# A change to a kernel

A Trainium2 kernel in raw Bass. Each change is traced through the code before it is run; then its result is given, and at the end why.

## The inputs

From the reference program:

~~~python
kernel_name = 'mk_decoder_postln_d1_seqx_r4_3af257'
~~~

The reference program's inputs, by name, type and shape:

~~~text
x: float32 [8, 256, 512]
ctx_2048: float32 [8, 256, 512]
L0_attn_cond: float32 [2, 128, 512]
L0_attn_Wq: float32 [512, 512]
L0_attn_bq: float32 [512]
L0_attn_Wkv: float32 [512, 1024]
L0_attn_bkv: float32 [1024]
L0_attn_Wp: float32 [512, 512]
L0_attn_bp: float32 [512]
L0_xattn_ln_w: float32 [512]
L0_xattn_ln_b: float32 [512]
L0_xattn_wq: float32 [2048, 512]
L0_xattn_wq_scale: float32 []
L0_xattn_q_in_scale: float32 [512]
L0_xattn_wqx: float32 [2048, 512]
L0_xattn_wqx_scale: float32 []
L0_xattn_qx_in_scale: float32 [512]
L0_xattn_wk: float32 [1024, 512]
L0_xattn_wk_scale: float32 []
L0_xattn_k_in_scale: float32 [512]
L0_xattn_wv: float32 [1024, 512]
L0_xattn_wv_scale: float32 []
L0_xattn_v_in_scale: float32 [512]
L0_xattn_w_kv_x: float32 [2048, 512]
L0_xattn_qln_w: float32 [128]
L0_xattn_qln_b: float32 [128]
L0_xattn_kln_w: float32 [128]
L0_xattn_kln_b: float32 [128]
L0_xattn_qxln_w: float32 [128]
L0_xattn_qxln_b: float32 [128]
L0_xattn_kxln_w: float32 [128]
L0_xattn_kxln_b: float32 [128]
L0_xattn_wproj: float32 [512, 4096]
L0_xattn_proj_w_scale: float32 []
L0_xattn_proj_in_scale: float32 []
L0_xattn_proj_smooth: float32 [4096]
L0_ffn_ln1_w: float32 [512]
L0_ffn_ln2_w: float32 [512]
L0_ffn_Wq: float32 [512, 512]
L0_ffn_Wk: float32 [512, 512]
L0_ffn_Wv: float32 [512, 512]
L0_ffn_Wo: float32 [512, 512]
L0_ffn_A: float32 [512, 16]
L0_ffn_B: float32 [16, 2048]
L0_ffn_W_in_base: float32 [2048, 512]
L0_ffn_W_up_base: float32 [2048, 512]
L0_ffn_W_down: float32 [512, 2048]
~~~

## The kernel

This version passes the check below. Parts that the changes do not touch are left out, as marked.

~~~python
from contextlib import ExitStack
import concourse.bass as bass
from concourse import mybir
F32 = mybir.dt.float32
F32R = mybir.dt.float32r
BF16 = mybir.dt.bfloat16
U16 = mybir.dt.uint16
ALU = mybir.AluOpType
ACT = mybir.ActivationFunctionType
AX = mybir.AxisListType
P = 128
D = 512
KB = D // P
TOK = 2048
TILES = TOK // P
NB, SEQ = 8, 256
KEYS = 256
HEADS1, HD1 = 16, 32
GROUPS, HPG, HD2 = 8, 2, 128
CATB = 2 * GROUPS * HPG
# ... lines 21 to 24 left out
def wait(eng, sem, value):
    if isinstance(value, int) and value <= 0:
        return
    eng.wait_ge(sem, value)
class Line:
    def __init__(self, eng, sem, per=0):
        self.eng, self.sem, self.per, self.base, self.k = eng, sem, per, 0, 0
    def at(self, n):
        assert self.k in (0, self.per), (self.k, self.per)
        self.base, self.k = n * self.per, 0
    def __call__(self, ins):
        ins.then_inc(self.sem, 1)
        self.k += 1
    def settle(self):
        self.eng.wait_ge(self.sem, self.base + self.k)
    def end(self):
        assert self.k == self.per, (self.k, self.per)
def f32(ap):
    return ap.bitcast(F32)
# ... lines 44 to 63 left out
def kv_stage(nc, m, kT, v_int, wp_hi, wp_lo, wq_hi, wq_lo, A):
    with ExitStack() as ctx:
# ... lines 66 to 144 left out
        def _(dve):
            line = Line(dve, dve_line)
# ... lines 147 to 149 left out
            line(nc.vector.tensor_tensor(wq_lo[:, :, :], wq[:, :, :], f32(wq_hi[:, :, :]), ALU.subtract))
# ... lines 151 to 165 left out
            line(nc.vector.tensor_scalar(kh, kh, MAGIC, MAGIC, ALU.add, ALU.subtract))
# ... lines 167 to 171 left out
            for a in range(3):
# ... lines 173 to 176 left out
                if a < 2:
                    for j in range(2):
                        kj = k_f[:, j, :].rearrange("p (h d) -> p h d", d=HD1)
                        line(nc.vector.tensor_tensor(kj, kj, k_part[:, j, :, a, :], ALU.subtract))
# ... lines 181 to 197 left out
            line(nc.vector.tensor_scalar(v_f[:, :, :], v_f[:, :, :], MAGIC, 127.0, ALU.subtract, ALU.min))
# ... lines 199 to 203 left out
            for f in range(KB):
                line(nc.vector.scalar_tensor_tensor(wp_lo[:, f, :], wp[:, f, :], v_fs[:, f:f + 1],
                                                    f32(wp_hi[:, f, :]), ALU.mult, ALU.subtract))
            line.settle()
def stage1(nc, A, x_sum):
    HG = HEADS1 // 2
    SCALE = 1.0 / HD1 ** 0.5
    with ExitStack() as outer:
# ... lines 212 to 244 left out
        pT_ps = [m.ps(f"pT_ps{i}", [P, 2, 2, 2 * P], BF16) for i in range(2)]
# ... lines 246 to 252 left out
        pT_done, pT_ready, pv_done = m.sem("pT_done"), m.sem("pT_ready"), m.sem("pv_done")
        o_ready, oT_done, oT_hi_ready, oT_ready = m.sem("o_ready"), m.sem("oT_done"), m.sem("oT_hi_ready"), m.sem("oT_ready")
        out_proj, y_ready, y_out = m.sem("out_proj"), m.sem("y_ready"), m.sem("y_out")
        head_line, tail_line, pool_line = m.sem("head_line"), m.sem("tail_line"), m.sem("pool_line")
        pool_go = m.sem("pool_go")
        block = ctx.enter_context(nc.Block())
        def tiles(eng, body):
            body(0)
            with eng.Fori(1, TILES - 1) as t:
                body(t)
            body(TILES - 1)
        @block.sync
        def _(sp):
# ... lines 266 to 268 left out
            def body(t):
                wait(sp, xT_split, t)
                sp.dma_start(xT[:, :, :], xT_d[:, :, bass.ds(t * P, P)]).then_inc(xT_in, 16)
                if not (isinstance(t, int) and t == 0):
                    sp.wait_ge(y_ready, t)
                    sp.dma_start(x_sum[bass.ds(t * P - P, P), :], y[:, :]).then_inc(y_out, 16)
                sp.dma_start(xrow[:, :], A["x"][bass.ds(t * P, P), :]).then_inc(row_in, 16)
            tiles(sp, body)
# ... lines 277 to 280 left out
        def _(pool):
            identity(nc, pool, ident[:, :], ident_ready, 0)
            identity(nc, pool, ident_f[:, :], ident_ready, 2)
            def body(t):
                pool.wait_ge(xT_in, 16 * t + 16)
                wait(pool, q_proj, t)
                pool.sem_inc(pool_go, 1)
                nc.gpsimd.tensor_scalar(xT_hi[:, :, :], xT[:, :, :], 1.0, None, ALU.mult).then_inc(pool_line, 1)
                pool.wait_ge(pool_line, t + 1)
                nc.gpsimd.tensor_tensor(xT_lo[:, :, :], xT[:, :, :], f32(xT_hi[:, :, :]), ALU.subtract
                                        ).then_inc(xT_split, 1)
            tiles(pool, body)
        @block.tensor
        def _(pe):
            def project(t):
                pe.wait_ge(xT_split, t + 1)
                wait(pe, y_ready, t - 1 if isinstance(t, int) else t - 1)
                for k in range(KB):
                    for n, (a, b) in enumerate(((xT_hi, wq_hi), (xT_hi, wq_lo), (xT_lo, wq_hi))):
                        last = nc.tensor.matmul(qp_ps[:, :], a[:, k, :], b[:, k, :], start=(k == 0 and n == 0),
                                                stop=(k == KB - 1 and n == 2))
                last.then_inc(q_proj, 1)
# ... lines 303 to 318 left out
            def transpose_p(t, g):
                pe.wait_ge(rounded, t * HG + g + 1)
                wait(pe, pT_ready, t * HG + g - 1)
                for i in range(2):
                    for kt in range(2):
                        last = nc.tensor.transpose(pT_ps[g % 2][:, i, kt, 0:P], p_q[:, g % 2, i, kt * P:(kt + 1) * P],
                                                   ident[:, :])
                last.then_inc(pT_done, 1)
            def weigh(t, g):
                pe.wait_ge(pT_ready, t * HG + g + 1)
                if g == 0:
                    wait(pe, o_ready, t)
                for i in range(2):
                    h = 2 * g + i
                    for kt in range(2):
                        last = nc.tensor.matmul(o_ps[:, h * HD1:(h + 1) * HD1], pT[:, g % 2, i, kt, :],
                                                v_int[:, kt, h * HD1:(h + 1) * HD1], start=(kt == 0), stop=(kt == 1))
                last.then_inc(pv_done, 1)
            def body(t):
                last_tile = isinstance(t, int) and t == TILES - 1
                score(t, 0)
                score(t, 1)
                for g in range(HG):
                    transpose_p(t, g)
                    if g:
                        weigh(t, g - 1)
                    if g + 2 < HG:
                        score(t, g + 2)
                    if g == 3 and not last_tile:
                        project(t + 1)
                    if g == 6 and not last_tile:
                        transpose_q(t + 1)
                weigh(t, HG - 1)
                pe.wait_ge(o_ready, t + 1)
                if not last_tile:
                    pe.wait_ge(qT_ready, t + 2)
                for k in range(KB):
                    last = nc.tensor.transpose(oT_ps[:, k * P:(k + 1) * P], o_f[:, k * P:(k + 1) * P], ident_f[:, :])
                last.then_inc(oT_done, 1)
                pe.wait_ge(oT_ready, t + 1)
                if not last_tile:
                    pe.wait_ge(q_read, t + 2)
                for k in range(KB):
                    for n, (a, b) in enumerate(((oT_hi, wp_hi), (oT_hi, wp_lo), (oT_lo, wp_hi))):
                        last = nc.tensor.matmul(qp_ps[:, :], a[:, k, :], b[:, k, :], start=(k == 0 and n == 0),
                                                stop=(k == KB - 1 and n == 2))
                last.then_inc(out_proj, 1)
            pe.wait_ge(ident_ready, 4)
            project(0)
            transpose_q(0)
            tiles(pe, body)
        @block.scalar
        def _(act):
# ... lines 372 to 375 left out
            def copy_p(t, g):
                act.wait_ge(pT_done, t * HG + g + 1)
                wait(act, pv_done, t * HG + g - 1)
                nc.scalar.copy(pT[:, g % 2, :, :, :].rearrange("p i k c -> p (i k) c"),
                               pT_ps[g % 2][:, :, :, 0:P].rearrange("p i k c -> p (i k) c")).then_inc(pT_ready, 1)
            def body(t):
                last_tile = isinstance(t, int) and t == TILES - 1
                par = t % 2
                for g in range(HG):
                    act.wait_ge(nmax_ready, t * HG + g + 1)
                    wait(act, rounded, t * HG + g - 1)
                    for i in range(2):
                        h = 2 * g + i
                        last = nc.scalar.activation(e_f[:, g % 2, i, :], s_ps[g % 2][:, i, :], ACT.Exp,
                                                    bias=nmax[:, h:h + 1], scale=q_s[:, par, h:h + 1]
                                                    if isinstance(par, int) else q_s[:, bass.ds(par, 1), h],
                                                    accum_out=den[:, h:h + 1])
                    last.then_inc(exped, 1)
                    if g:
                        copy_p(t, g - 1)
                copy_p(t, HG - 1)
                if not last_tile:
                    copy_q(t + 1)
                act.wait_ge(oT_done, t + 1)
                wait(act, out_proj, t)
                nc.scalar.copy(oT_hi[:, :, :].rearrange("p k c -> p (k c)"), oT_ps).then_inc(oT_hi_ready, 1)
            copy_q(0)
            tiles(act, body)
        @block.vector
        def _(dve):
            head = Line(dve, head_line, 8)
            tail = Line(dve, tail_line, 3 * HG + 1)
            def quantise_q(t):
                head.at(t)
                q3 = q_f[:, :].rearrange("p (h d) -> p h d", d=HD1)
                par = t % 2
                qs = q_s[:, par, :] if isinstance(par, int) else q_s[:, bass.ds(par, 1), :].rearrange("p a h -> p (a h)")
# ... lines 413 to 415 left out
                head(nc.vector.tensor_reduce(q_am[:, :], q3, axis=AX.X, op=ALU.max, apply_absolute_value=True))
                head.settle()
                head(nc.vector.tensor_scalar(q_t[:, :], q_am[:, :], SCALE / 127.0, 1e-8, ALU.mult, ALU.max))
                head.settle()
                head(nc.vector.tensor_scalar(qs, q_t[:, :], 1.0, None, ALU.mult))
                head(nc.vector.reciprocal(q_r[:, :], q_t[:, :]))
                head.settle()
                head(nc.vector.tensor_scalar(q_r[:, :], q_r[:, :], SCALE, None, ALU.mult))
                head.settle()
                head(nc.vector.tensor_tensor(q3, q3, q_r[:, :].unsqueeze(2).to_broadcast([P, HEADS1, HD1]), ALU.mult))
                head.settle()
                head(nc.vector.tensor_scalar(q_f[:, :], q_f[:, :], MAGIC, MAGIC, ALU.add, ALU.subtract))
                head.settle()
                head(nc.vector.tensor_scalar(q_rep[:, :, 0, :], q3, 127.0, -127.0, ALU.min, ALU.max))
                head.settle()
                nc.vector.tensor_copy(q_rep[:, :, 1:3, :],
                                      q_rep[:, :, 0:1, :].to_broadcast([P, HEADS1, 2, HD1])).then_inc(q_int, 1)
            def maximum(t, g):
                par = t % 2
                qs = (q_s[:, par, 2 * g:2 * g + 2] if isinstance(par, int)
# ... lines 436 to 442 left out
            def body(t):
                last_tile = isinstance(t, int) and t == TILES - 1
                tail.at(t)
                maximum(t, 0)
                for g in range(HG):
# ... lines 448 to 453 left out
                    nc.vector.tensor_scalar(p_q[:, g % 2, :, :], e_m[:, :, :], MAGIC, 255.0, ALU.subtract, ALU.min
# ... lines 455 to 466 left out
                nc.vector.tensor_tensor(oT_lo[:, :, :].rearrange("p k c -> p (k c)"), oT_ps,
                                        f32(oT_hi[:, :, :]).rearrange("p k c -> p (k c)"), ALU.subtract
# ... lines 469 to 477 left out
            tiles(dve, body)
def norm_stage(nc, stage, src, dst):
    G, EPS = 4, 1e-5
    N = TILES // G
    with ExitStack() as ctx:
# ... lines 483 to 521 left out
        def _(dve):
            for n in range(N):
# ... lines 524 to 534 left out
                for j in range(G):
                    i = n * G + j
                    last = nc.vector.tensor_scalar(y[n % 2][:, j, :], x[n % 2][:, j, :], mv[:, i, 0:1],
                                                   rstd[:, i:i + 1], ALU.subtract, ALU.mult)
# ... lines 539 to 545 left out
def prepare(nc, stage, x_d, cols_d, kinds, xq, ctx_d, c_hi, c_lo):
    EPS, J = 1e-5, TG // P
    K = len(kinds)
    with ExitStack() as ctx:
# ... lines 550 to 569 left out
        craw = m.sb("craw", [P, KB, TG]) if c_hi is not None else None
        @block.sync
        def _(sp):
            sp.dma_start(cols[:, :, :], cols_d).then_inc(consts, 16)
            for n in range(NTG):
# ... lines 575 to 577 left out
                if c_hi is not None:
# ... lines 579 to 584 left out
        def _(pool):
# ... lines 586 to 588 left out
            for n in range(NTG):
# ... lines 590 to 593 left out
                if c_hi is not None:
# ... lines 595 to 598 left out
                    nc.gpsimd.tensor_tensor(c_lo[:, :, s], craw[:, :, :], f32(c_hi[:, :, s]), ALU.subtract
# ... lines 600 to 624 left out
        def _(dve):
            line = Line(dve, line_sem)
            dve.wait_ge(consts, 16)
            line(nc.vector.reciprocal(rsc[:, :, :], cols[:, 2:6, :]))
            for n in range(NTG):
# ... lines 630 to 640 left out
                for j in range(J):
                    last = nc.vector.tensor_scalar(x[:, j, :], x[:, j, :], mv[:, j, 0:1], rstd[:, j:j + 1],
                                                   ALU.subtract, ALU.mult)
                last.then_inc(normed, 1)
                for k in range(KB):
                    u = n * KB + k
                    dve.wait_ge(lnT_ready, u + 1)
                    for i, kind in enumerate(kinds):
# ... lines 649 to 661 left out
                        last = nc.vector.tensor_tensor(xq[i][:, k, n * TG:(n + 1) * TG], t[:, :], c[:, :], ALU.subtract)
# ... lines 663 to 666 left out
def attend(nc, stage, A, w_d, sc_d, lncols_d, rsmooth_d, blk0, xq, c_hi, c_lo, cat_d):
    cross = c_hi is not None
    QW, KV = HPG * HD2, HD2
    WC = QW + 2 * KV
    J = SEQ // P
# ... lines 672 to 674 left out
    units = GROUPS * NB
    with ExitStack() as ctx:
# ... lines 677 to 682 left out
        rsm, rsmr = m.sb("rsm", [P, GROUPS * HPG]), m.sb("rsmr", [P, GROUPS * HPG])
# ... lines 684 to 694 left out
        pT_hi, pT_lo = m.sb("pT_hi", [P, 2, 4, P], F32R), m.sb("pT_lo", [P, 2, 4, P], F32R)
# ... lines 696 to 698 left out
        cat = m.sb("cat", [P, HPG, SEQ], BF16)
        pp_ps = m.ps("pp_ps", [P, J, WC])
        t_ps = m.ps("t_ps", [P, HPG * SEQ])
        s_ps = m.ps("s_ps", [P, 4, KEYS])
        pT_ps = m.ps("pT_ps", [P, 2, 4, P])
        o_ps = m.ps("o_ps", [P, HPG, SEQ])
        names = ("consts w_in w_split ident_ready projected v_hi_ready mv_ready rstd_ready normed qkT_done qkf_ready "
                 "qk_hi_ready qk_split scored nmax_ready exped rden_ready p_ready pT_done pT_hi_ready pT_ready weighed clipped "
                 "cat_ready cat_out w_hi_ready head_line tail_line y_sum scales_ready dve_go max_ready")
        S = {n: m.sem(n) for n in names.split()}
        (consts, w_in, w_split, ident_ready, projected, v_hi_ready, mv_ready, rstd_ready, normed, qkT_done, qkf_ready,
         qk_hi_ready, qk_split, scored, nmax_ready, exped, rden_ready, p_ready, pT_done, pT_hi_ready, pT_ready, weighed, clipped,
         cat_ready, cat_out, w_hi_ready, head_line, tail_line, y_sum, scales_ready, dve_go, max_ready) = S.values()
# ... lines 712 to 727 stand in the diff
                    part[:, bass.ds(par, 1), k, c0:c1].rearrange("p a c -> p (a c)"))
        def ahead(g, b, n, by):
            if isinstance(n, int) and not 0 <= n + by < units:
                return None
            b += by
            return (g + b // NB if b // NB else g), b % NB, n + by
        @block.sync
        def _(sp):
            w_v = w_d.rearrange("g (k p) n -> g p k n", p=P)
            def load_w(g):
                wait(sp, w_split, KB * g)
                if isinstance(g, int):
                    sp.dma_start(w_raw[:, :, :], w_v[g]).then_inc(w_in, 16)
                else:
                    sp.dma_start(w_raw[:, :, :], w_v[bass.ds(g, 1)].rearrange("a p k n -> p (a k) n")).then_inc(w_in, 16)
            sp.dma_start(wsc[:, :, :], sc_d).then_inc(consts, 16)
            sp.dma_start(lnc[:, :], lncols_d).then_inc(consts, 16)
            sp.dma_start(rsmr[:, :], rsmooth_d).then_inc(consts, 16)
            load_w(0)
            def body(g, b, n):
                if b == 1 and not (isinstance(g, int) and g == GROUPS - 1):
                    load_w(g + 1)
                sp.wait_ge(cat_ready, n + 1)
                blk = blk0 + g * HPG
# ... lines 752 to 771 stand in the diff
                            last = nc.tensor.matmul(pp_ps[:, j, QW:WC], c[:, k, tok], weights(w, g, k, QW, WC),
                                                    start=(k == 0 and y == 0), stop=(k == KB - 1 and y == 2))
                last.then_inc(projected, 1)
            def transpose_qk(g, b, n, kind):
                if kind == 0:
                    pe.wait_ge(normed, J * n + J)
                    wait(pe, qkf_ready, 2 * n)
                else:
                    pe.wait_ge(qkf_ready, 2 * n + 1)
                blocks = range(4) if kind == 0 else range(4, 6)
                for i in blocks:
                    c = (i - blocks[0]) * P
                    last = nc.tensor.transpose(t_ps[:, c:c + P], qk_n[:, i, :], ident[:, :])
# ... lines 785 to 794 left out
            def transpose_p(n):
                pe.wait_ge(p_ready, n + 1)
                wait(pe, pT_ready, n)
                for kt in range(2):
                    for i in range(4):
                        last = nc.tensor.transpose(pT_ps[:, kt, i, :], p_n[:, i, kt * P:(kt + 1) * P], ident[:, :])
                    last.then_inc(pT_done, 1)
            def weigh(g, b, n):
                pe.wait_ge(pT_ready, n + 1)
                wait(pe, clipped, n)
                for kt in range(2):
                    for a, (v, p) in enumerate(((v_hi, pT_hi), (v_hi, pT_lo), (v_lo, pT_hi))):
                        last = nc.tensor.matmul(o_ps[:, :, :].rearrange("p h t -> p (h t)"), v[:, b % NV, kt, :],
                                                p[:, kt, :, :].rearrange("p i c -> p (i c)"),
                                                start=(kt == 0 and a == 0), stop=(kt == 1 and a == 2))
                last.then_inc(weighed, 1)
# ... lines 811 to 826 stand in the diff
                project(0, 0, 0, j)
            for kind in range(2):
                transpose_qk(0, 0, 0, kind)
            for j in range(J):
                project(0, 1, 1, j)
            rotate(pe, body)
            weigh(GROUPS - 1, NB - 1, units - 1)
        @block.scalar
        def _(act):
            def values(g, b, n, j):
                act.wait_ge(projected, J * n + j + 1)
                nc.scalar.copy(v_hi[:, b % NV, j, :], pp_ps[:, j, QW + KV:WC]).then_inc(v_hi_ready, 1)
            def affine(g, b, n, kind):
                cols = QKC[kind]
                act.wait_ge(qkT_done, 2 * n + kind + 1)
                wait(act, qk_split, 2 * n - 1 + kind)
                nc.scalar.activation(qk_f[:, cols], t_ps[:, 0:cols.stop - cols.start], ACT.Identity,
                                     bias=lnc[:, 2 * kind + 1:2 * kind + 2], scale=lnc[:, 2 * kind:2 * kind + 1]
                                     ).then_inc(qkf_ready, 1)
                act.wait_ge(qkf_ready, 2 * n + kind + 1)
                wait(act, scored, n)
                nc.scalar.copy(qk_hi[:, cols], qk_f[:, cols]).then_inc(qk_hi_ready, 1)
            def normalise_p(n, heads):
                for i in heads:
                    last = nc.scalar.mul(p_n[:, i, :], e_f[:, i, :], rden[:, i:i + 1])
                return last
            def weights_hi(g, k):
                if k == 0:
                    act.wait_ge(w_in, 16 * g + 16)
                for i, c0, c1 in KINDS:
                    last = nc.scalar.mul(weights(w_hi, g, k, c0, c1), w_raw[:, k, c0:c1], wsum[:, i, k:k + 1])
                if cross:
                    last = nc.scalar.copy(weights(w_hi, g, k, QW, WC), w_raw[:, k, QW:WC])
                last.then_inc(w_hi_ready, 1)
            def body(g, b, n):
                after, second, k = ahead(g, b, n, 1), ahead(g, b, n, 2), next_weights(g, b)
                act.wait_ge(nmax_ready, n + 1)
                for i in range(4):
# ... lines 865 to 888 stand in the diff
                weights_hi(0, k)
            for j in range(J):
                values(0, 0, 0, j)
            for kind in range(2):
                affine(0, 0, 0, kind)
            for j in range(J):
                values(0, 1, 1, j)
            rotate(act, body)
        @block.gpsimd
        def _(pool):
            identity(nc, pool, ident[:, :], ident_ready, 0)
            nc.gpsimd.memset(half[:, :], -0.5).then_inc(ident_ready, 1)
            pool.wait_ge(ident_ready, 3)
            def inverse_deviation(g, b, n, j):
                pool.wait_ge(mv_ready, J * n + j + 1)
                nc.gpsimd.tensor_tensor(rstd[:, j, :], ve[:, j, :], half[:, :], ALU.pow).then_inc(rstd_ready, 1)
            def split(g, b, n, kind):
                cols = QKC[kind]
                pool.wait_ge(qk_hi_ready, 2 * n + kind + 1)
                nc.gpsimd.tensor_tensor(qk_lo[:, cols], qk_f[:, cols], f32(qk_hi[:, cols]), ALU.subtract).then_inc(qk_split, 1)
            def add_power(g, b, n):
                pool.wait_ge(clipped, n + 1)
                nc.gpsimd.tensor_tensor(yt[:, :, :], yb[:, :, :], rc[:, :, :], ALU.add).then_inc(y_sum, 1)
            def round_output(g, b, n):
                pool.wait_ge(y_sum, n + 1)
# ... lines 914 to 944 stand in the diff
                dve.sem_inc(dve_go, 1)
                for i, c0, c1 in KINDS:
                    last = nc.vector.scalar_tensor_tensor(weights(w_lo, g, k, c0, c1), w_raw[:, k, c0:c1],
                                                          wsum[:, i, k:k + 1], f32(weights(w_hi, g, k, c0, c1)),
                                                          ALU.mult, ALU.subtract)
                if cross:
                    last = nc.vector.tensor_tensor(weights(w_lo, g, k, QW, WC), w_raw[:, k, QW:WC],
                                                   f32(weights(w_hi, g, k, QW, WC)), ALU.subtract)
                last.then_inc(w_split, 1)
# ... lines 954 to 961 stand in the diff
                head(last)
                head.settle()
                dve.sem_inc(dve_go, 1)
                for i in range(3):
                    last = nc.vector.bn_aggr(mv[:, j, i, :], st[:, j, i, :])
                head(last)
                head.settle()
                nc.vector.tensor_scalar(ve[:, j, :], mv[:, j, :, 1], EPS, None, ALU.add).then_inc(mv_ready, 1)
                nc.vector.tensor_tensor(v_lo[:, b % NV, j, :], pp_ps[:, j, QW + KV:WC], f32(v_hi[:, b % NV, j, :]),
                                        ALU.subtract)
            def normalise(g, b, n, j):
                dve.wait_ge(rstd_ready, J * n + j + 1)
                wait(dve, qkT_done, 2 * n)
                for i in range(3):
# ... lines 976 to 987 stand in the diff
                wait(dve, cat_ready, n)
                for h in range(HPG):
                    r = (rsm[:, g * HPG + h:g * HPG + h + 1] if isinstance(g, int) else
                         rsm[:, bass.ds(g * HPG + h, 1)])
                    last = nc.vector.tensor_scalar(yc[:, h, :], o_ps[:, h, :], r, FP8_MAX, ALU.mult, ALU.min)
                tail(last)
                tail.settle()
                tail(nc.vector.tensor_scalar(yb[:, :, :], yc[:, :, :], -FP8_MAX, None, ALU.max))
                tail.settle()
                tail(nc.vector.tensor_scalar(rc[:, :, :].bitcast(U16), yb[:, :, :].bitcast(U16), 0x7F80, None,
                                             ALU.bitwise_and))
                tail.settle()
                round_power(nc, rc[:, :, :], yb).then_inc(clipped, 1)
# ... lines 1001 to 1025 stand in the diff
            nc.vector.reciprocal(rsm[:, :], rsmr[:, :]).then_inc(scales_ready, 1)
            dve.wait_ge(scales_ready, 1)
            for k in range(KB):
                weights_lo(0, k)
            moments(0, 0, 0, 0)
            normalise(0, 0, 0, 0)
            moments(0, 0, 0, 1)
# ... lines 1033 to 1041 stand in the diff
        m = Mem(nc, ctx, "s2")
        xq = [m.sb(f"xq{i}", [P, KB, TOK], F32R) for i in range(3)]
        prepare(nc, "ps", x1, A["ln_cols"], [0, 1, 2], xq, None, None, None)
        attend(nc, "as", A, A["w_self"], A["sc_self"], A["lnc_self"], A["smooth"][0], 0, xq, None, None, cat_d)
        prepare(nc, "px", x1, A["ln_cols"], [3], xq[:1], A["ctxT"], xq[1], xq[2])
        attend(nc, "ax", A, A["w_cross"], A["sc_cross"], A["lnc_cross"], A["smooth"][1], CATB // 2, xq, xq[1], xq[2],
               cat_d)
def stage3(nc, A, x1, cat_d, x_sum):
    WB = 2
    with ExitStack() as ctx:
        m = Mem(nc, ctx, "s3")
        w_hi, w_lo = m.sb("w_hi", [P, CATB, D], F32R), m.sb("w_lo", [P, CATB, D], F32R)
        raw = [m.sb(f"raw{i}", [P, WB, D]) for i in range(2)]
# ... lines 1055 to 1109 left out
        def _(dve):
            dve.wait_ge(consts, 16)
            nc.vector.tensor_tensor(scale[:, :], sc[:, 0:1], sc[:, 1:2], ALU.mult).then_inc(scale_ready, 1)
            for i in range(NW):
# ... lines 1114 to 1117 left out
                nc.vector.tensor_tensor(w_lo[:, s, :], raw[i % 2][:, :, :], f32(w_hi[:, s, :]), ALU.subtract
# ... lines 1119 to 1127 left out
def modulation_weights(nc, A, m, qk_w, vm_w, a_w):
    with ExitStack() as ctx:
# ... lines 1130 to 1164 left out
        def _(dve):
            line = Line(dve, line_sem)
# ... lines 1167 to 1180 left out
            for (hi, lo), src in ((qk_w, raw), (vm_w, vm_f), (a_w, a_f)):
                line(nc.vector.tensor_tensor(lo[:, :, :], src[:, :, :], f32(hi[:, :, :]), ALU.subtract))
            line.settle()
def stage4(nc, A, x2, xnT_d, modh_d):
    J, NBLK = SEQ // P, KB
    SCALE, EPS = 1.0 / HD1 ** 0.5, 1e-6
    with ExitStack() as outer:
# ... lines 1188 to 1211 left out
        pT_ps = m.ps("pT_ps", [P, 2, 4, P])
        ha_ps, mod_ps = m_ps[0:RANK, 0:SEQ], m_ps[0:RANK, SEQ:2 * SEQ]
        names = ("ident_ready mask_ready x_in0 x_in1 sq_line ve_ready rstd_ready normed xT_out0 xT_out1 "
                 "fill_done fill_hi fill_split ha_done scored masked copied line_a nmax_ready exped rden_ready "
                 "p01_ready p23_ready pT_done pT_hi pT_ready weighed tanh_ready modh_ready modh_out")
        (ident_ready, mask_ready, x_in0, x_in1, sq_line, ve_ready, rstd_ready, normed, xT_out0, xT_out1,
         fill_done, fill_hi, fill_split, ha_done, scored, masked, copied, line_a, nmax_ready, exped, rden_ready,
         p01_ready, p23_ready, pT_done, pT_hi, pT_ready, weighed, tanh_ready, modh_ready, modh_out) = (
            m.sem(n) for n in names.split())
# ... lines 1221 to 1224 left out
        UNITS = 4 * NB
# ... lines 1226 to 1237 left out
        def _(sp):
# ... lines 1239 to 1250 left out
            for b in range(NB):
                if b + 2 < NB:
                    load(b + 2)
                if b + 1 < NB:
# ... lines 1255 to 1257 left out
            for i in range(2):
                sp.wait_ge(xT_out[i], 16 * NB)
            sp.wait_ge(modh_out, 16 * NB)
        @block.gpsimd
        def _(pool):
# ... lines 1263 to 1267 left out
            def normalise(u):
                pool.wait_ge(rden_ready, u + 1)
                if u:
                    pool.wait_ge(pT_done, 2 * u)
                for h in (2, 3):
                    nc.gpsimd.tensor_scalar(p_n[:, h, 0, :], e_f[:, h, 0, :], rden[:, h, 0:1], None, ALU.mult)
                    last = nc.gpsimd.tensor_scalar(p_n[:, h, 1:3, :], e_f[:, h, 1:3, :], rden[:, h, 1:2], None, ALU.mult)
                last.then_inc(p23_ready, 1)
# ... lines 1276 to 1285 left out
            normalise(0)
            for u in range(UNITS):
                b, g = u // 4, u % 4
                if u + 1 < UNITS:
                    normalise(u + 1)
                if g == 2 and b + 2 < NB:
                    power(b + 2)
        @block.tensor
        def _(pe):
# ... lines 1295 to 1328 left out
            def score(u):
# ... lines 1330 to 1334 left out
                for blk, (j, kt) in enumerate(((0, 0), (1, 0), (1, 1))):
                    for n, (z, w) in enumerate(parts):
                        for h in range(4):
                            r = slice(h * HD1, (h + 1) * HD1)
                            last = nc.tensor.matmul(s_ps[:, h, blk, :], qkT[b % 2][z][r, g, j * P:(j + 1) * P],
                                                    qkT[b % 2][w][r, KB + g, kt * P:(kt + 1) * P], start=(n == 0), stop=(n == 2))
                last.then_inc(scored, 1)
            def transpose_p(u, i):
                pe.wait_ge((p01_ready, p23_ready)[i], u + 1)
                if u or i:
                    pe.wait_ge(pT_ready, 2 * u + i)
                for h in range(2):
                    for blk in range(3):
                        last = nc.tensor.transpose(pT_ps[:, h, blk, :], p_n[:, 2 * i + h, blk, :], ident[:, :])
                last.then_inc(pT_done, 1)
            def weigh(u):
# ... lines 1351 to 1353 left out
                pe.wait_ge(pT_ready, 2 * u + 2)
# ... lines 1355 to 1368 left out
            for u in range(UNITS):
                b, g = u // 4, u % 4
                slots = SLOTS[g] if b + 1 < NB else (None, None)
# ... lines 1372 to 1375 left out
                if slots[0] is not None:
# ... lines 1377 to 1380 left out
                if slots[1] is not None:
                    fill(b + 1, slots[1])
        @block.scalar
        def _(act):
# ... lines 1385 to 1406 left out
            def copy_p(u, i):
# ... lines 1408 to 1410 left out
                nc.scalar.copy(pT[0][:, HALF[i], :, :], pT_ps[:, :, 0:3, :]).then_inc(pT_hi, 1)
# ... lines 1412 to 1422 left out
            for u in range(UNITS):
                b, g = u // 4, u % 4
                slots = SLOTS[g] if b + 1 < NB else (None, None)
# ... lines 1426 to 1435 left out
                for s in slots:
                    if s is not None:
                        keep_high(b + 1, s)
            tanh(NB - 1)
        @block.vector
        def _(dve):
            line = Line(dve, line_a)
# ... lines 1443 to 1456 left out
            def keep_low(b, s):
# ... lines 1458 to 1461 left out
                nc.vector.tensor_tensor(lo, f_ps[:, :], f32(hi), ALU.subtract).then_inc(fill_split, 1)
# ... lines 1463 to 1477 left out
            def normalise(u):
                dve.wait_ge(exped, 2 * u + 2)
                if u:
                    dve.wait_ge(p23_ready, u)
                    dve.wait_ge(pT_done, 2 * u - 1)
                nc.vector.reciprocal(rden[:, :, :], den[:, :, :]).then_inc(rden_ready, 1)
                dve.wait_ge(rden_ready, u + 1)
                for h in (0, 1):
                    nc.vector.tensor_scalar(p_n[:, h, 0, :], e_f[:, h, 0, :], rden[:, h, 0:1], None, ALU.mult)
                    last = nc.vector.tensor_scalar(p_n[:, h, 1:3, :], e_f[:, h, 1:3, :], rden[:, h, 1:2], None, ALU.mult)
                last.then_inc(p01_ready, 1)
            def split_p(u, i):
                dve.wait_ge(pT_hi, 2 * u + i + 1)
                nc.vector.tensor_tensor(pT[1][:, HALF[i], :, :].rearrange("p h a c -> p h (a c)"),
                                        pT_ps[:, :, 0:3, :].rearrange("p h a c -> p h (a c)"),
                                        f32(pT[0][:, HALF[i], :, :]).rearrange("p h a c -> p h (a c)"),
                                        ALU.subtract).then_inc(pT_ready, 1)
# ... lines 1495 to 1510 left out
            normalise(0)
            add_mask(1)
            maxima(1)
            for u in range(UNITS):
                b, g = u // 4, u % 4
                slots = SLOTS[g] if b + 1 < NB else (None, None)
                if g == 0 and b:
                    modulate(b - 1)
                split_p(u, 0)
                if u + 2 < UNITS:
                    add_mask(u + 2)
                split_p(u, 1)
                if u + 2 < UNITS:
                    maxima(u + 2)
                if slots[0] is not None:
                    keep_low(b + 1, slots[0])
                if u + 1 < UNITS:
                    normalise(u + 1)
                if slots[1] is not None:
                    keep_low(b + 1, slots[1])
                if b + 2 < NB:
# ... lines 1532 to 1535 left out
            modulate(NB - 1)
def stage5(nc, A, x2, xnT_d, modh_d, x_sum):
# ... lines 1538 to 1541 left out
    with ExitStack() as ctx:
# ... lines 1543 to 1597 left out
        def _(pool):
            for n in range(N):
# ... lines 1600 to 1604 left out
                nc.gpsimd.tensor_tensor(mr[1][:, :], mh[:, :], f32(mr[0][:, :]), ALU.subtract).then_inc(mr_ready, 1)
                for f in range(FB):
                    u = n * FB + f
                    pool.wait_ge(a_hi, u + 1)
                    nc.gpsimd.tensor_tensor(a_r[1][:, f, :], a_f[u % 2][:, :], f32(a_r[0][:, f, :]), ALU.subtract
# ... lines 1610 to 1664 left out
        def _(dve):
            def split_w(c):
# ... lines 1667 to 1674 left out
                for i in range(2):
                    for k in range(KB):
                        nc.vector.scalar_tensor_tensor(w[i][1][:, k, :], raw[i][:, k, :], ln[:, 1, k:k + 1],
                                                       f32(w[i][0][:, k, :]), ALU.mult, ALU.subtract)
                nc.vector.tensor_tensor(w[2][1][:, :, :], raw[2][:, :, :], f32(w[2][0][:, :, :]), ALU.subtract
# ... lines 1680 to 1695 left out
            nc.vector.tensor_tensor(b_w[1][:, :], b_raw[:, :], f32(b_w[0][:, :]), ALU.subtract).then_inc(b_ready, 1)
# ... lines 1697 to 1725 left out
def kernel(**inputs):
# ... lines 1727 to 1742 left out
    arrays |= {
# ... lines 1744 to 1748 left out
        "smooth": c(xa("proj_smooth").reshape(2, GROUPS * HPG, P).transpose(0, 2, 1)),
    }
    by_group = lambda a: a.reshape(GROUPS, -1, D).transpose(0, 2, 1)
    kvx = xa("w_kv_x")
    arrays["w_self"] = c(np.concatenate([by_group(xa("wq")), by_group(xa("wk")), by_group(xa("wv"))], 2))
    arrays["w_cross"] = c(np.concatenate([by_group(xa("wqx")), by_group(kvx[:GROUPS * P]), by_group(kvx[GROUPS * P:])], 2))
    def scales(names):
        last = np.stack([np.broadcast_to(xa(n + "_scale"), (P,)) for n in names] + [np.broadcast_to(xa(names[0] + "_scale"), (P,))], 1)
# ... lines 1757 to 1773 left out
~~~

## The check

Each version is built for the chip and then run in the instruction-level simulator with its race detector on. The run must end, and the outputs must be finite and agree with the reference within bounds. A version can fail by a data race, a semaphore race, a deadlock, NaN or inf, wrong values, a read of memory that it has not written, or a refusal by the build. The simulator fills memory that was never written with NaN and refuses most reads of bytes that still belong to an earlier tile.

## Change 1, to the kernel above

~~~diff
--- before.py
+++ after.py
@@ -712,16 +712,18 @@
         block = ctx.enter_context(nc.Block())
         QKC = (slice(0, HPG * SEQ), slice(HPG * SEQ, QK))
         KINDS = ((0, 0, QW),) if cross else ((0, 0, QW), (1, QW, QW + KV), (2, QW + KV, WC))
-        def rotate(eng, body):
-            body(0, 0, 0)
+        def rotate(eng, body, peel=3):
+            for b in range(peel):
+                body(0, b, b)
             with eng.Fori(0, GROUPS - 1) as g:
-                for b in range(1, NB):
+                for b in range(peel, NB):
                     body(g, b, g * NB + b)
-                body(g + 1, 0, g * NB + NB)
-            for b in range(1, NB):
+                for b in range(peel):
+                    body(g + 1, b, g * NB + (NB + b))
+            for b in range(peel, NB):
                 body(GROUPS - 1, b, (GROUPS - 1) * NB + b)
         def next_weights(g, b):
-            return b - 2 if 2 <= b < 2 + KB and not (isinstance(g, int) and g == GROUPS - 1) else None
+            return b - 4 if 4 <= b < 4 + KB and not (isinstance(g, int) and g == GROUPS - 1) else None
         def weights(part, g, k, c0, c1):
             par = g % 2
             return (part[:, par, k, c0:c1] if isinstance(par, int) else
@@ -752,20 +754,22 @@
                 dst = (cat_d[blk:blk + HPG, :, b * SEQ:(b + 1) * SEQ] if isinstance(g, int) else
                        cat_d[bass.ds(blk, HPG), :, b * SEQ:(b + 1) * SEQ])
                 sp.dma_start(dst.rearrange("h p t -> p h t"), cat[:, :, :]).then_inc(cat_out, 16)
-            rotate(sp, body)
+            rotate(sp, body, 1)
             sp.wait_ge(cat_out, 16 * units)
         @block.tensor
         def _(pe):
-            def project(g, b, n, j):
+            def project(g, b, n, j, share=None):
                 if b == 0 and j == 0:
                     pe.wait_ge(w_split, KB * g + KB)
                 wait(pe, normed, J * n - J + j + 1)
                 tok = slice(b * SEQ + j * P, b * SEQ + (j + 1) * P)
-                for i, c0, c1 in KINDS:
+                for i, c0, c1 in {0: KINDS[:1], 1: KINDS[1:], None: KINDS}[share]:
                     for k in range(KB):
                         for y, w in enumerate((w_hi, w_lo)):
                             last = nc.tensor.matmul(pp_ps[:, j, c0:c1], xq[i][:, k, tok], weights(w, g, k, c0, c1),
                                                     start=(k == 0 and y == 0), stop=(k == KB - 1 and y == 1))
+                if share == 0:
+                    return
                 if cross:
                     for k in range(KB):
                         for y, (c, w) in enumerate(((c_hi, w_hi), (c_hi, w_lo), (c_lo, w_hi))):
@@ -811,16 +815,18 @@
             def body(g, b, n):
                 before, after, second = (ahead(g, b, n, by) for by in (-1, 1, 2))
                 score(n)
+                if second:
+                    project(*second, 0)
                 if before:
                     weigh(*before)
                 if after:
                     transpose_qk(*after, 0)
                 if second:
-                    project(*second, 0)
+                    project(*second, 1, 0)
                 if after:
                     transpose_qk(*after, 1)
                 if second:
-                    project(*second, 1)
+                    project(*second, 1, 1)
                 transpose_p(n)
             pe.wait_ge(ident_ready, 3)
             for j in range(J):
@@ -865,24 +871,24 @@
                     last = nc.scalar.activation(e_f[:, i, :], s_ps[:, i, :], ACT.Exp, bias=nmax[:, i:i + 1], scale=SCALE,
                                                 accum_out=den[:, i:i + 1])
                 last.then_inc(exped, 1)
-                if after:
-                    affine(*after, 0)
+                if second:
+                    values(*second, 0)
                 act.wait_ge(rden_ready, n + 1)
                 wait(act, pT_done, 2 * n)
                 normalise_p(n, (0, 1))
-                if second:
-                    values(*second, 0)
+                if after:
+                    affine(*after, 0)
+                normalise_p(n, (2, 3)).then_inc(p_ready, 1)
                 if after:
                     affine(*after, 1)
-                normalise_p(n, (2, 3)).then_inc(p_ready, 1)
-                if k is not None:
-                    weights_hi(g + 1, k)
                 if second:
                     values(*second, 1)
                 wait(act, weighed, n)
                 for kt in range(2):
                     act.wait_ge(pT_done, 2 * n + kt + 1)
                     nc.scalar.copy(pT_hi[:, kt, :, :], pT_ps[:, kt, :, :]).then_inc(pT_hi_ready, 1)
+                if k is not None:
+                    weights_hi(g + 1, k)
             act.wait_ge(consts, 48)
             act.wait_ge(scales_ready, 1)
             for k in range(KB):
@@ -914,31 +920,29 @@
                 wait(pool, cat_out, 16 * n)
                 nc.gpsimd.tensor_tensor(cat[:, :, :], yt[:, :, :], rc[:, :, :], ALU.subtract).then_inc(cat_ready, 1)
             def body(g, b, n):
-                before, after, second = (ahead(g, b, n, by) for by in (-1, 1, 2))
-                if before:
-                    add_power(*before)
+                earlier, after, second = (ahead(g, b, n, by) for by in (-2, 1, 2))
                 if after:
-                    split(*after, 0)
+                    inverse_deviation(*after, 1)
+                if earlier:
+                    add_power(*earlier)
+                    round_output(*earlier)
                 if second:
                     inverse_deviation(*second, 0)
                 if after:
+                    split(*after, 0)
                     split(*after, 1)
-                if second:
-                    inverse_deviation(*second, 1)
-                if before:
-                    round_output(*before)
             for j in range(J):
                 inverse_deviation(0, 0, 0, j)
             for kind in range(2):
                 split(0, 0, 0, kind)
-            for j in range(J):
-                inverse_deviation(0, 1, 1, j)
+            inverse_deviation(0, 1, 1, 0)
             rotate(pool, body)
-            add_power(GROUPS - 1, NB - 1, units - 1)
-            round_output(GROUPS - 1, NB - 1, units - 1)
+            for b in (NB - 2, NB - 1):
+                add_power(GROUPS - 1, b, units - NB + b)
+                round_output(GROUPS - 1, b, units - NB + b)
         @block.vector
         def _(dve):
-            head = Line(dve, head_line, 4)
+            head = Line(dve, head_line, 2)
             tail = Line(dve, tail_line, 3)
             def weights_lo(g, k):
                 dve.wait_ge(w_hi_ready, KB * g + k + 1)
@@ -954,8 +958,7 @@
             def segment(i, j):
                 return pp_ps[:, j, i * HD2:(i + 1) * HD2]
             def moments(g, b, n, j):
-                if j == 0:
-                    head.at(n)
+                head.at(J * n + j)
                 dve.wait_ge(v_hi_ready, J * n + j + 1)
                 for i in range(3):
                     last = nc.vector.bn_stats(st[:, j, i, :], segment(i, j))
@@ -976,12 +979,12 @@
                     last = nc.vector.tensor_scalar(qk_n[:, J * i + j, :], segment(i, j), mv[:, j, i, 0:1],
                                                    rstd[:, j, i:i + 1], ALU.subtract, ALU.mult)
                 last.then_inc(normed, 1)
-            def split_p(g, b, n):
-                for kt in range(2):
-                    dve.wait_ge(pT_hi_ready, 2 * n + kt + 1)
-                    last = nc.vector.tensor_tensor(pT_lo[:, kt, :, :], pT_ps[:, kt, :, :], f32(pT_hi[:, kt, :, :]),
-                                                   ALU.subtract)
-                last.then_inc(pT_ready, 1)
+            def split_p(g, b, n, kt):
+                dve.wait_ge(pT_hi_ready, 2 * n + kt + 1)
+                last = nc.vector.tensor_tensor(pT_lo[:, kt, :, :], pT_ps[:, kt, :, :], f32(pT_hi[:, kt, :, :]),
+                                               ALU.subtract)
+                if kt:
+                    last.then_inc(pT_ready, 1)
             def clip_output(g, b, n):
                 tail.at(n)
                 dve.wait_ge(weighed, n + 1)
@@ -1001,25 +1004,28 @@
             def body(g, b, n):
                 before, after, second = (ahead(g, b, n, by) for by in (-1, 1, 2))
                 k = next_weights(g, b)
+                if after:
+                    moments(*after, 1)
                 if before:
-                    split_p(*before)
-                if after:
-                    normalise(*after, 1)
+                    split_p(*before, 0)
                 dve.wait_ge(scored, n + 1)
                 nc.vector.tensor_reduce(mx[:, :], s_ps[:, :, :], axis=AX.X, op=ALU.max, negate=True).then_inc(max_ready, 1)
                 dve.wait_ge(max_ready, n + 1)
                 nc.vector.tensor_scalar(nmax[:, :], mx[:, :], SCALE, None, ALU.mult).then_inc(nmax_ready, 1)
                 if before:
-                    clip_output(*before)
+                    split_p(*before, 1)
+                if after:
+                    normalise(*after, 1)
                 dve.wait_ge(exped, n + 1)
                 nc.vector.reciprocal(rden[:, :], den[:, :]).then_inc(rden_ready, 1)
                 if second:
                     moments(*second, 0)
+                if before:
+                    clip_output(*before)
+                if second:
+                    normalise(*second, 0)
                 if k is not None:
                     weights_lo(g + 1, k)
-                if second:
-                    normalise(*second, 0)
-                    moments(*second, 1)
             dve.wait_ge(consts, 48)
             for i in range(3):
                 nc.vector.tensor_scalar(wsum[:, i, :], wsc[:, i, :], wsc[:, 3, i:i + 1], None, ALU.mult)
@@ -1033,9 +1039,9 @@
             normalise(0, 0, 0, 1)
             moments(0, 1, 1, 0)
             normalise(0, 1, 1, 0)
-            moments(0, 1, 1, 1)
             rotate(dve, body)
-            split_p(GROUPS - 1, NB - 1, units - 1)
+            for kt in range(2):
+                split_p(GROUPS - 1, NB - 1, units - 1, kt)
             clip_output(GROUPS - 1, NB - 1, units - 1)
 def stage2(nc, A, x1, cat_d):
     with ExitStack() as ctx:
~~~

### Trace

Step 1. Hunks, in order.
- `rotate` gains `peel=3`. `next_weights` moves from `b - 2` for b 2..5 to `b - 4` for b 4..7.
- sync keeps `rotate(sp, body, 1)`. `project` gains `share`, splitting pp_ps[:, 1] by KINDS.
- PE body: `project(*second, 0)` moves ahead of `weigh(*before)`; j = 1 is in two shares.
- ACT body: `values(*second, 0)` precedes the rden wait, the affines move, `weights_hi` goes last.
- Pool: output work is two units late (`earlier`), `inverse_deviation(*after, 1)` comes first, the splits last.
- DVE: `Line(dve, head_line, 2)`, `head.at(J * n + j)`, `split_p` per kt, `moments(*after, 1)` first, `weights_lo` last.
- Epilogues and prologues of Pool and DVE are adapted.

Step 2. Does `rotate` still visit each unit once? Peeled: n = 0, 1, 2. Loop at g = 0: b = 3..7 gives n = 3..7, then b = 0..2 at g = 1 gives 8..10. At g = 6 it ends on n = 58. The tail is b = 3..7 at g = 7, n = 59..63. That is 64 units. With peel 1 the sync engine also makes 64.

Step 3. `head` counts. Each `moments` call issues two: bn_stats and bn_aggr. The base is (2n+j)·2. The calls run (0,0), (0,1), (1,0), then (n+1,1), (n+2,0) per body, so bases are 0, 2, 4, 6, 8. `at` finds k either 0 or 2. The count is right. `mv_ready` and `rstd_ready` follow the same order on DVE and Pool, and `inverse_deviation` waits `J * n + j + 1`, which matches.

Step 4. Are the shares of pp_ps[:, 1] legal? A row of WC = 512 fp32 is one 2 KiB bank. The Trainium skill's PSUM page says a first matmul clears bits over the whole bank, not data, which harms only a group still open. Each KINDS group finishes its k and y loops before the next starts, across the shares too, and transpose_qk in between writes t_ps. In the cross case `KINDS[1:]` is empty, but `last` comes from the cross loop. Share 0 returns before `projected`. No fault.

Step 5. Does the earlier project(second, 0) overwrite live pp_ps[:, 0]? For unit n+2 it waits normed 2(n+2)−2+0+1 = 2n+3, which is `normalise(n+1, 0)`. The v_lo read was issued earlier on that same DVE queue, and normalise waits rstd_ready behind it. Share 0 of j = 1 waits 2n+4, normalise(n+1, 1). Both banks are released.

Step 6. `values(n+2, 0)` may now run before `weigh(n−1)` has read v_hi. The slots are `b % NV`, and NV is on a line left out. With NV = 3 units n+2 and n−1 would share a slot within a group; with 4 they would not. No verdict is rested on this.

Step 7. p path. `split_p(n−1, 0)` waits pT_hi_ready 2n−1 and `split_p(n−1, 1)` waits 2n; the second raises pT_ready to n, before PE's `weigh(n−1)`, which waits for n. The kt halves of pT_ps are 4·128·4 = 2048 bytes, one bank each, so the copy of kt = 1 and the split of kt = 0 use different banks. `normalise_p(2, 3)` of unit n precedes the exps of n+1 on ACT, and the next reciprocal waits on exped n+2. Ordered.

Step 8. Output path. DVE `clip_output(n−1)` waits cat_ready n−1, meaning `round_output(n−2)`. Pool body n does that after `inverse_deviation(n+1, 1)`, whose moments are first in DVE body n. The Pool work needs clipped n−1, made in DVE body n−1. No cycle; yb and rc stay protected. The Pool epilogue handles units 62 and 63, so none is lost.

Step 9. qk path. `affine(n+1, 0)` waits qk_split 2n+1 and kind 1 waits 2n+2, both reached by Pool at the end of body n−1. `score(n)` needs splits of unit n, also from body n−1. The lines of `score` are left out.

Step 10. Weights timing. Is w_split complete when PE wants it? `project` has: `if b == 0 and j == 0: pe.wait_ge(w_split, KB * g + KB)`. In body b = 6 of group 0, n = 6, `second = ahead(0, 6, 6, 2)` gives b = 8, so (1, 0, 8). After `score(6)`, PE waits for w_split ≥ 4·1+4 = 8.

Step 11. Count w_split. The DVE prologue does `weights_lo(0, k)` for four k: 4. Body 4 does k = 0: 5. Body 5 does k = 1: 6. Body 6 does k = 2: 7, and body 7 does k = 3: 8. Under the old `b - 2`, k = 3 was in body 5, so 8 was reached before the wait in body 6. Now the eighth increment belongs to body 7.

Step 12. Can DVE reach body 7 while PE stands there? DVE body 6 has `moments(*second, 0)` for unit 8 ahead of `weights_lo`. It waits v_hi_ready ≥ 2·8+0+1 = 17. ACT raises that in `values(1, 0, 8, 0)`, which waits `projected` ≥ 17. Projected 17 comes from the very project(…, 8, 0) that PE has not started. DVE and ACT both stop in body 6 with w_split at 6. Even past that, body 7 on DVE waits scored 8, from PE's body 7.

Step 13. Could another place supply the increments? The only `.then_inc(w_split, 1)` printed for attend is in `weights_lo`, called in the prologue with g = 0 and in the body with `next_weights`. The body's calls follow the moments wait in queue order. Sync's `load_w(1)` in body 1 waits w_split 4 and passes; it adds nothing. ACT's `weights_hi(1, 2)` is also behind `values`. The cycle PE → DVE → ACT → PE is closed on every schedule, at unit 6 of the first attend.

Step 14. Weighing. The counts, banks and output order checked hold for the units before 6; the unseen NV leaves a possible earlier race, uncertain. The late weights preparation is certain: PE waits for 8 while only 6 can be reached. The forecast is a deadlock in group 0, body b = 6.

Verdict before the run: it deadlocks (chance of passing: 3 in 100).

### Result

The version deadlocked.

~~~text
DeadlockException: Deadlock detected!
simulate(): machine quiescent with 12 timeline(s) still parked — deadlock:
  Core 0: ACT waits for PE, PE waits for DVE, DVE waits for ACT.
  The program has branches, so an instruction said to be still to come may never run.
  Core 0: ACT is stuck at I-4924 (TensorCopy, kernel.py:844): as_projected (Sem104) is 16 and must be >= 17. PE I-3343 (Matmult, kernel.py:769) adds 1 on each pass of its loop, and PE is stuck in that loop at I-23106; 21 more instructions would add to it.
  Core 0: PE is stuck at I-23106 (FusedRegOps, just before kernel.py:769): as_w_split (Sem102) is 6 and must be >= 8. DVE I-6086 (TensorScalarPtr, kernel.py:951) adds 1 on each pass of its loop, and DVE is stuck in that loop at I-6244; 3 more instructions would add to it.
  Co
~~~

## Trying a fix

Steps 10 to 13 found this cycle: PE wants as_w_split 8 and has 6, DVE waits behind ACT, and ACT wants as_projected 17 and has 16. Preparation must end in body 5; starting at b = 2 also needs peel=2, so the last group's test sees an integer g.

~~~diff
--- before.py
+++ after.py
@@ -713,5 +713,5 @@
         QKC = (slice(0, HPG * SEQ), slice(HPG * SEQ, QK))
         KINDS = ((0, 0, QW),) if cross else ((0, 0, QW), (1, QW, QW + KV), (2, QW + KV, WC))
-        def rotate(eng, body, peel=3):
+        def rotate(eng, body, peel=2):
             for b in range(peel):
                 body(0, b, b)
@@ -724,5 +724,5 @@
                 body(GROUPS - 1, b, (GROUPS - 1) * NB + b)
         def next_weights(g, b):
-            return b - 4 if 4 <= b < 4 + KB and not (isinstance(g, int) and g == GROUPS - 1) else None
+            return b - 2 if 2 <= b < 2 + KB and not (isinstance(g, int) and g == GROUPS - 1) else None
         def weights(part, g, k, c0, c1):
             par = g % 2
~~~

Bodies 2 to 5 raise w_split to 8 before PE's body 6. With peel=3 the loop would prepare a ninth group from body(g + 1, 2); peel=2 leaves that body to the integer tail. Unit 2 now runs in the loop, where its earlier unit is 0 and cat_out is waited for at 0. load_w(1) needs only cat_ready 1 from Pool's body 2. Later bodies and the left-out NV remain risks, but a pass is likely. Chance of passing: 83 in 100.

The patched version passed the check.

The run bears out the cause: with both lines changed, the run ends. The patched version was not run on a chip. The patch cures the cycle and gives up the later weight preparation and one peeled body. `peel=2` was not tested alone. "Preparation must end in body 5" is too strict: body 6 would do if `weights_hi` preceded `values(*second, 0)` and `weights_lo` preceded `moments(*second, 0)`; that order was not run. No printed wait makes PE start body 6 after the eighth increment; it is enough that the increments of bodies 2 to 5 need nothing from PE's body 6. `load_w(1)` also waits for w_split 4, which DVE's prologue supplies.

## Why change 1 failed

The rule comes from the code: an increment must not sit behind a wait that needs it. Before the change, `b - 2` gave group 1's last block to body 5, one body before the look-ahead first asked for the whole group; and `rotate` ran only b = 0 of group `g + 1` inside the loop, where no weights are prepared. A chip would hang too (not run), since these semaphore waits could never be met.

The trace in hindsight. The forecast before the run was right. Step 10, with the count in steps 11 and 12, decided it. Step 6 rested on NV, which is left out; the patched version keeps `values(*second, 0)` in that place and the simulator reported no race there, which settles nothing about a chip. Step 9 did not see the lines of `score`. The head counts and output order of steps 3 and 8 also stand in the patched version. Step 2 counted the units rightly, but its split between the peeled bodies and the loop is no longer that of the patched version, which peels two.

To carry over. When a software-pipelined kernel moves preparation work to a later iteration, count its semaphore up to the iteration where the look-ahead first waits for it, not to the iteration that nominally uses it, and check that the missing increments are not queued behind that wait through other engines.
